# A change to a kernel

A Trainium2 kernel in raw Bass. Each change is traced through the code before it is run; then its result is given, and at the end why.

## The inputs

The reference program's inputs, by name, type and shape:

~~~text
x: float32 [3125, 128]
src: int32 [103125]
dst: int32 [103125]
edge_attr_32: float32 [103125, 32]
L0_gnn_Wq: float32 [256, 128]
L0_gnn_bq: float32 [256]
L0_gnn_Wk: float32 [256, 128]
L0_gnn_bk: float32 [256]
L0_gnn_Wv: float32 [256, 128]
L0_gnn_bv: float32 [256]
L0_gnn_We: float32 [256, 32]
L0_gnn_Wskip: float32 [128, 128]
L0_gnn_bskip: float32 [128]
L0_gnn_ln1_g: float32 [128]
L0_gnn_ln1_b: float32 [128]
L0_gnn_W1: float32 [256, 128]
L0_gnn_b1: float32 [256]
L0_gnn_W2: float32 [128, 256]
L0_gnn_b2: float32 [128]
L0_gnn_ln2_g: float32 [128]
L0_gnn_ln2_b: float32 [128]
L1_gnn_W0: float32 [128, 256]
L1_gnn_as0: float32 [4, 64]
L1_gnn_ad0: float32 [4, 64]
L1_gnn_b0: float32 [256]
L1_gnn_W1: float32 [256, 256]
L1_gnn_as1: float32 [4, 64]
L1_gnn_ad1: float32 [4, 64]
L1_gnn_b1: float32 [256]
L1_gnn_W2: float32 [256, 128]
L1_gnn_as2: float32 [4, 32]
L1_gnn_ad2: float32 [4, 32]
L1_gnn_b2: float32 [128]
L2_gnn_base_w_src: float32 [128, 128]
L2_gnn_spline_w_src: float32 [128, 128, 11]
L2_gnn_base_w_dst: float32 [128, 128]
L2_gnn_spline_w_dst: float32 [128, 128, 11]
L2_gnn_double_attn: float32 [1, 4, 32]
L2_gnn_bias: float32 [128]
L2_gnn_prelu_a: float32 []
L3_gnn_Wq: float32 [4, 128, 32]
L3_gnn_Wk: float32 [4, 128, 32]
L3_gnn_Wv: float32 [4, 128, 32]
~~~

## The kernel

This version passes the check below. Parts that the changes do not touch are left out, as marked.

~~~python
from contextlib import ExitStack
import numpy as np
import concourse.bass as bass
from concourse import mybir
F32 = mybir.dt.float32
I32 = mybir.dt.int32
BF16 = mybir.dt.bfloat16
ALU = mybir.AluOpType
ACT = mybir.ActivationFunctionType
X = mybir.AxisListType.X
P = 128
N = 3125
E = 103125
# ... lines 14 to 22 left out
GE = 2 * P
CT = 24
GC = CT // 2
NGR = (E + NB * (GE - 1)) // GE
SIZES = [GC] * 34 + [7, 6, 6]
NCH = len(SIZES)
BASE = [sum(SIZES[:k]) for k in range(NCH + 1)]
SHORT = [k for k in range(NCH) if SIZES[k] < GC]
FULL = SHORT[0]
RG = 6
RB = 2
QK = 4
QN = QK * P
# ... lines 36 to 38 left out
HALO = GE + 2
EPAIRS = E + 1 + GE + 2
ROW = CT + 2
assert BASE[NCH] == NGR and QN >= -(-NGR // RG) * RG and SHORT == list(range(FULL, NCH)) and SIZES == sorted(SIZES)[::-1]
# ... lines 43 to 49 left out
    def sb(self, name, shape, dt=F32, stack=None):
        return (stack or self.keep).enter_context(self.nc.sbuf_tensor(name, shape, dt))
    def dram(self, name, shape, dt=F32):
        return self.nc.dram_tensor(name, shape, dt, kind="Internal").ap()
class Phase:
# ... lines 55 to 64 left out
    def sb(self, name, shape, dt=F32):
        return self.stack.enter_context(self.nc.sbuf_tensor(f"{self.name}_{name}", shape, dt))
    def ps(self, name, shape, dt=F32):
        return self.stack.enter_context(self.nc.psum_tensor(f"{self.name}_{name}", shape, dt))
# ... lines 69 to 76 left out
class Chain:
# ... lines 78 to 80 left out
    def begin(self, i):
# ... lines 82 to 84 left out
        elif isinstance(i, int):
# ... lines 86 to 106 left out
def bcast(ap, shape, axis):
    return ap.unsqueeze(axis).to_broadcast(shape)
def prepare(c, T, x_in, heads_in, dst_rows, pairs, W, table):
    nc = c.nc
    ph = Phase(c, "prep")
# ... lines 112 to 115 left out
    i_grp = ph.sb("i_grp", [P, QK], I32)
    j128 = ph.sb("j128", [P, 1])
    qid = ph.sb("qid", [P, QK])
    heads_i = ph.sb("heads_i", [NB, EROWS], I32)
    heads = ph.sb("heads", [NB, EROWS])
    junk = ph.sb("junk", [NB, EROWS])
    before = ph.sb("before", [NB, 1])
    tile_f = ph.sb("tile_f", [NB, 1])
    tile_i = ph.sb("tile_i", [NB, 1], I32)
    row_i = ph.sb("row_i", [NB, P], I32)
    row_f = ph.sb("row_f", [NB, P])
    inside = ph.sb("inside", [NB, 1])
    begin = ph.sb("begin", [NB, 1])
    beginB = ph.sb("beginB", [NB, P])
    S = ph.sb("S", [P, NB + 1])
    cnt = ph.sb("cnt", [P, NB])
    ng_i = ph.sb("ng_i", [P, NB], I32)
    ng = ph.sb("ng", [P, NB])
    one25 = ph.sb("one25", [P, NB])
    qinc = ph.sb("qinc", [P, NB])
    qst = ph.sb("qst", [P, NB])
    D = ph.sb("D", [P, NB])
    dD = ph.sb("dD", [P, NB])
    ge = ph.sb("ge", [P, QK, NB])
    geD = ph.sb("geD", [P, QK, NB])
    blk1 = ph.sb("blk1", [P, QK])
    e0r = ph.sb("e0r", [P, QK])
    e0 = ph.sb("e0", [P, QK])
    e0i = ph.sb("e0i", [P, QK], I32)
    blk128 = ph.sb("blk128", [P, QK])
    gp = ph.sb("gp", [P, QK, HALO, 2], I32)
# ... lines 147 to 153 stand in the diff
    meta = ph.sb("meta", [P, QK, 6])
    meta_row = ph.sb("meta_row", [1, QN, 6])
    firsts = ph.sb("firsts", [1, NCH])
    pt = ph.ps("pt", [P, 8, 512])
    node_in = NodeIn(c, T, ph, pt, W, table)
    d_pen = c.dram("d_pen", [2 * QN, P + 1])
    d_meta = c.dram("d_meta", [QN, 6])
    def cols(tab, half):
        return tab.rearrange("p (q u) -> p q u", u=2)[:, :, half]
    with nc.Block() as block:
        @block.gpsimd
        def _(g):
            g.iota(i_col[:], [[P, 1]], base=0, channel_multiplier=1).then_inc(s("iotas"), 1)
            g.iota(i_blk[:], [[P, 1]], base=0, channel_multiplier=P).then_inc(s("iotas"), 1)
            g.iota(i_row[:], [[1, P]], base=0, channel_multiplier=0).then_inc(s("iotas"), 1)
            g.iota(i_grp[:], [[P, QK]], base=0, channel_multiplier=1).then_inc(s("iotas"), 1)
            g.memset(T.ident[:], 0.0).then_inc(s("blank"), 1)
            g.memset(T.pen[:], 0.0).then_inc(s("pen_blank"), 1)
            g.wait_ge(s("blank"), 1)
            g.affine_select(out=T.ident[:], in_=T.ident[:], compare_op=ALU.not_equal, fill=1.0, base=0,
                            pattern=[[-1, P]], channel_multiplier=1).then_inc(s("masks"), 1)
            g.wait_ge(s("tile_ready"), 1)
            g.indirect_dma_start(out=row_i[:], out_offset=None, in_=dst_rows[:, :],
                                 in_offset=bass.IndirectOffsetOnAxis(ap=tile_i[:], axis=0)
                                 ).then_inc(s("row_in"), 16)
            g.wait_ge(s("e0i"), 1)
            for k in range(QK):
# ... lines 181 to 184 left out
        def _(sp):
# ... lines 186 to 191 left out
            sp.wait_ge(s("rel_b"), 1)
            sp.dma_start(T.d_rel.rearrange("(k q) e -> q k e", k=QK), rel_b[:]).then_inc(s("rel_out"), 16)
            sp.wait_ge(s("penf"), 1)
            rows = d_pen.rearrange("(k q u) e -> u q k e", k=QK, u=2)
# ... lines 196 to 198 left out
            sp.dma_start(d_meta.rearrange("(k q) o -> q k o", k=QK), meta[:]).then_inc(s("meta_out"), 16)
            sp.wait_ge(s("pen_out"), 32)
            sp.wait_ge(s("pen_blank"), 1)
            for h in range(4):
                sp.dma_start(T.pen[h * ROW:h * ROW + CT, 0:FULL, :],
                             d_pen[0:FULL * CT, :].rearrange("(c t) e -> t c e", t=CT)).then_inc(s("pen_in"), 16)
                for k in SHORT:
                    sp.dma_start(T.pen[h * ROW:h * ROW + 2 * SIZES[k], k, :],
                                 d_pen[2 * BASE[k]:2 * BASE[k + 1], :]).then_inc(s("pen_in"), 16)
# ... lines 208 to 214 left out
        def _(pe):
            pe.wait_ge(s("masks"), 1)
            pe.wait_ge(s("beginB"), 1)
            pe.transpose(pt[:, 7, 0:NB], beginB[:], T.ident[0:NB, 0:NB]).then_inc(s("begin_ps"), 1)
            pe.wait_ge(s("weights_in"), 48)
            node_in.tensor(pe, 0)
            for n, (tag, of) in enumerate((("relf", relf), ("srcf", srcf), ("later", later))):
                pe.wait_ge(s(tag), 1)
                for u in range(2):
                    bank = 5 + (2 * n + u) % 3
                    if 2 * n + u >= 2:
                        pe.wait_ge(s("cols"), 2 * n + u - 2)
                    for k in range(QK):
                        last = pe.transpose(pt[:, bank, k * P:(k + 1) * P], of[:, k, u * P:(u + 1) * P], T.ident[:])
                    last.then_inc(s("cols_ps"), 1)
            node_in.tensor(pe, 1)
            pe.wait_ge(s("firsts"), 1)
            pe.wait_ge(s("cols"), 6)
            pe.matmul(pt[:, 5, 0:NCH], T.ones[:], firsts[:], start=True, stop=True).then_inc(s("firsts_ps"), 1)
            for i in range(2, NG):
                node_in.tensor(pe, i)
        @block.vector
        def _(v):
            ch = Chain(v, s("dve"))
            ch.begin(0)
            v.memset(T.xs[:, NB - 1, :], 0.0).then_inc(s("x_pad"), 1)
            v.memset(T.ones[:], 1.0)
            v.memset(T.one[:], 1.0)
            v.memset(one25[:], 1.0)
            v.memset(T.pent[:], LOW)
            v.wait_ge(s("iotas"), 4)
            v.tensor_copy(j128[:], i_blk[:])
            v.tensor_copy(T.iota[:], i_row[:])
            v.tensor_copy(T.pid[:], i_col[:])
            v.wait_ge(s("masks"), 1)
# ... lines 250 to 255 stand in the diff
            ch.link(v.tensor_scalar(junk[:], heads[:], j128[0:NB, :], 0.0, ALU.is_lt, ALU.add, accum_out=before[:]))
            ch.link(v.tensor_scalar(tile_f[:], before[:], -1.0, 0.0, ALU.add, ALU.max))
            v.tensor_copy(tile_i[:], tile_f[:]).then_inc(s("tile_ready"), 1)
            v.wait_ge(s("row_in"), 16)
            ch.link(v.tensor_copy(row_f[:], row_i[:]))
            ch.link(v.tensor_scalar(junk[:, 0:P], row_f[:], j128[0:NB, :], 0.0, ALU.is_lt, ALU.add, accum_out=inside[:]))
            ch.link(v.scalar_tensor_tensor(begin[:], tile_f[:], float(P), inside[:], ALU.mult, ALU.add))
            v.tensor_copy(beginB[:], begin[:].to_broadcast([NB, P])).then_inc(s("beginB"), 1)
            v.memset(S[:, NB:NB + 1], float(E))
            v.wait_ge(s("begin_ps"), 1)
            ch.link(v.tensor_copy(S[:, 0:NB], pt[:, 7, 0:NB]))
            ch.link(v.tensor_tensor(cnt[:], S[:, 1:NB + 1], S[:, 0:NB], ALU.subtract))
            ch.link(v.tensor_scalar(cnt[:], cnt[:], float(GE - 1), None, ALU.add))
            ch.link(v.tensor_copy(ng_i[:], cnt[:]))
            ch.link(v.tensor_single_scalar(ng_i[:], ng_i[:], GE.bit_length() - 1, ALU.arith_shift_right))
            ch.link(v.tensor_copy(ng[:], ng_i[:]))
            ch.link(v.tensor_tensor_scan(qinc[:], one25[:], ng[:], 0.0, ALU.mult, ALU.add))
            ch.link(v.tensor_tensor(qst[:], qinc[:], ng[:], ALU.subtract))
            v.tensor_tensor(ge[:], bcast(qst[:], [P, QK, NB], 1), bcast(qid[:], [P, QK, NB], 2), ALU.is_le)
            ch.link(v.scalar_tensor_tensor(D[:], qst[:], -float(GE), S[:, 0:NB], ALU.mult, ALU.add))
            v.tensor_copy(dD[:, 0:1], D[:, 0:1])
            ch.link(v.tensor_tensor(dD[:, 1:NB], D[:, 1:NB], D[:, 0:NB - 1], ALU.subtract))
            v.tensor_reduce(blk1[:], ge[:], X, ALU.add)
            ch.link(v.tensor_tensor(geD[:], ge[:], bcast(dD[:], [P, QK, NB], 1), ALU.mult))
            ch.link(v.tensor_reduce(e0r[:], geD[:], X, ALU.add))
            ch.link(v.scalar_tensor_tensor(e0[:], qid[:], float(GE), e0r[:], ALU.mult, ALU.add))
# ... lines 282 to 286 left out
            v.nop(nofuse=True).then_inc(s("meta"), 1)
# ... lines 288 to 291 left out
            v.wait_ge(s("edges_in"), QK * 16)
            ch.link(v.tensor_copy(dstf[:], gp[:, :, :, 1]))
            v.tensor_tensor(relf[:], dstf[:, :, 1:GE + 1], bcast(blk128[:], [P, QK, GE], 2), ALU.subtract
                            ).then_inc(s("relf"), 1)
            v.wait_ge(s("relf"), 1)
            v.tensor_scalar(rel_b[:], relf[:], 255.0, None, ALU.min).then_inc(s("rel_b"), 1)
            v.tensor_copy(srcf[:], gp[:, :, 1:GE + 1, 0]).then_inc(s("srcf"), 1)
            ch.link(v.tensor_tensor(newf[:], dstf[:, :, 1:GE + 2], dstf[:, :, 0:GE + 1], ALU.not_equal))
            v.tensor_scalar(penf[:], newf[:], LOW, None, ALU.mult).then_inc(s("penf"), 1)
            v.tensor_scalar(later, newf[:, :, 0:GE], 0.0, NEG, ALU.is_equal, ALU.mult).then_inc(s("later"), 1)
# ... lines 302 to 312 left out
            for k in SHORT:
                v.tensor_copy(firsts[:, k:k + 1], T.rel[0:1, 2 * BASE[k]:2 * BASE[k] + 1])
# ... lines 315 to 317 left out
            v.tensor_copy(T.blk[:], meta_row[:, :, 0])
            v.tensor_copy(T.e0[:], meta_row[:, :, 1])
            for d in range(2):
                at = 1 - d
                whole = meta_row[:, 0:BASE[FULL], 2 + 2 * d:4 + 2 * d].rearrange("p (c g) o -> p c g o", g=GC)
                v.tensor_copy(T.pent[:, 0:FULL, d, at:CT + at].rearrange("p c (g u) -> p c g u", u=2), whole)
                for k in SHORT:
                    n = 2 * SIZES[k]
                    v.tensor_copy(T.pent[:, k, d, at:n + at].rearrange("p (g u) -> p g u", u=2),
                                  meta_row[:, BASE[k]:BASE[k + 1], 2 + 2 * d:4 + 2 * d])
                    v.memset(T.pent[:, k, d, n + at:CT + at], 0.0)
            v.wait_ge(s("firsts_ps"), 1)
            v.tensor_scalar(T.chosen[:], pt[:, 5, 0:NCH], T.pid[:], None, ALU.is_equal).then_inc(s("chosen"), 1)
            for i in range(2, NG):
                node_in.vector(v, in_ch, i)
        @block.scalar
        def _(a):
            for i in range(NG):
                node_in.scalar(a, i)
            a.wait_ge(s("h_out"), 16 * NG)
    ph.close()
def message_pass(c, T, name, kind, H, C, W, F, table, nd, acc, attr=None, att=None, ring=None, own_to=None):
    nc = c.nc
    ph = Phase(c, name)
    s = ph.sem
    gat, conv, dot, gatv2 = [kind == k for k in ("gat", "conv", "dot", "gatv2")]
# ... lines 344 to 350 stand in the diff
    offT = ph.sb("offT", [P, 2, 2 * P], BF16)
    EXB, SCB = {"gat": (2, 4), "conv": (2, 3), "dot": (3, 3), "gatv2": (3, 3)}[kind]
    ixb = ph.sb("ixb", [P, RING, CT], I32)
    lg = ph.sb("lg", [P, RING if conv else 1, HT])
    shrink = ph.sb("shrink", [P, H])
    ex_ps = ph.ps("ex_ps", [P, 4 if conv else EXB, 512])
    sc_ps = ph.ps("sc_ps", [P, SCB, 512])
    mx_ps = ph.ps("mx_ps", [P, 512])
    if not conv:
        off = ph.sb("off", [P, 2, 2, P], BF16)
    if gatv2:
        z = ph.sb("z", [P, 2, 2, F])
        raw = ph.sb("raw", [P, H * CT])
        inval = ph.sb("inval", [P, CT])
        top1 = ph.sb("top1", [P, 1])
        most = ph.sb("most", [1, 4])
        delta = ph.sb("delta", [1, 2])
        both = ph.sb("both", [P, 2])
    else:
        low = ph.sb("low", [P, HT])
        shrink_log = ph.sb("shrink_log", [P, H])
        fwd, bwd, whole = [ph.sb(n, [HT, P]) for n in ("fwd", "bwd", "whole")]
        runs = ph.sb("runs", [1, 2, HT + 1])
        into = ph.sb("into", [HT, 2])
        delta = ph.sb("delta", [1, H])
        passes = ph.sb("passes", [1, 2, HT])
        pen = ph.sb("pen", [HT, P + 1])
        V_T, ROWS, INTO, WHOLE, DELTA = 0, P, 352, 360, 480
        row_of = lambda d: mx_ps[0:1, ROWS + d * HT:ROWS + (d + 1) * HT]
    by_head = lambda ap: ap.rearrange("p (h t) -> p h t", h=H)
# ... lines 381 to 393 left out
    if conv:
# ... lines 395 to 400 left out
    with nc.Block() as block:
        @block.gpsimd
        def _(gp):
            for ch in range(NCH):
                r = ch % RING
                gp.wait_ge(s("ix"), ch + 1)
                for g in range(SIZES[ch]):
                    if ch >= RING:
                        gp.wait_ge(s("scat"), BASE[ch - RING] + g + 1)
                    gp.nop(nofuse=True)
                    for u in range(2):
                        t = 2 * g + u
                        width = P if conv else W
                        gp.indirect_dma_start(out=ring[:, r, t, 0:width], out_offset=None, in_=table[:, :],
                                              in_offset=bass.IndirectOffsetOnAxis(ap=ixb[:, r, t:t + 1], axis=0)
                                              ).then_inc(s(f"got{r * GC + g}"), 16)
        @block.sync
        def _(sp):
            def landed(ch):
                for g in range(SIZES[ch]):
                    sp.wait_ge(s(f"got{ch % RING * GC + g}"), 32 * (ch // RING) + 32)
                sp.nop(nofuse=True).then_inc(s("chunk_in"), 1)
            def numbers(k):
                behind(sp, s("ohT"), RG * (k - RB + 1))
                sp.dma_start(rel_row[:, k % RB].rearrange("p g e -> p (g e)"),
                             T.d_rel[RG * k:RG * (k + 1), :].rearrange("g e -> (g e)").partition_broadcast(P)
                             ).then_inc(s(f"rel_in{k % RB}"), 16)
            def attributes(ch, r, g):
                n = BASE[ch] + g
                first = sp.value_load(T.e0[0:1, bass.ds(n, 1)], min_val=0, max_val=E)
                if ch >= RING:
                    sp.wait_ge(s("scat"), BASE[ch - RING] + g + 1)
                sp.dma_start(ring[:, r, 2 * g:2 * g + 2, P:P + 32],
                             attr[bass.ds(first, GE), :].rearrange("(u p) f -> p u f", p=P)
                             ).then_inc(s(f"attr_in{r * GC + g}"), 16)
            def own_rows(i, to):
# ... lines 437 to 443 stand in the diff
                if gat and ch:
                    landed(ch - 1)
                if ch == RING and own_to is not None:
                    for i in range(NG):
                        own_rows(i, own_to)
            if gat:
                landed(NCH - 1)
            if kept is not None:
                for i in range(NG):
                    sp.wait_ge(s("scat"), BASE[NCH - RING + ((i + 1) * G - 1) // CT + 1])
# ... lines 454 to 462 stand in the diff
        @block.vector
        def _(v):
            mc = Chain(v, s("dve_max"), {"gat": 5, "dot": 2, "conv": 2, "gatv2": 6}[kind])
            def one_hot(i, g):
                m = BASE[i] + g
                for u in range(2):
                    last = v.tensor_scalar(oh[:, m % 4, u, :], T.iota[:], T.rel[:, bass.ds(m * 2 + u, 1)], None,
                                           ALU.is_equal)
                last.then_inc(s("oh"), 1)
            def logits(i, r, g, use, at):
                n = BASE[i] + g
                if conv and at == 0:
                    v.wait_ge(s(f"got{r * GC + g}"), 32 * use + 32)
                    v.wait_ge(s(f"attr_in{r * GC + g}"), 16 * use + 16)
                    behind(v, s("logits"), 2 * n)
                    for u in range(2):
                        t = 2 * g + u
                        v.wait_ge(s("ex"), 2 * n + u + 1)
                        for h in range(H):
                            last = v.scalar_tensor_tensor(junk[:, u, h, :], ring[:, r, t, :], 1.0,
                                                          ex_ps[:, 2 * (n % 2) + u, h * W:(h + 1) * W], ALU.mult, ALU.mult,
                                                          accum_out=lg[:, r, h * ROW + t:h * ROW + t + 1])
                        last.then_inc(s("logits"), 1)
                if dot:
                    val = prod[:, n % 2]
                    if at == 0:
# ... lines 489 to 491 left out
                        v.nop(nofuse=True)
# ... lines 493 to 501 left out
                if gatv2:
                    val = z[:, n % 2].rearrange("p u (h c) -> p u h c", h=H)
                    if at == 0:
# ... lines 505 to 507 left out
                        v.nop(nofuse=True)
# ... lines 509 to 522 left out
            def messages(i, r, g):
                if conv:
# ... lines 525 to 528 left out
                if gatv2:
                    rows = rows.rearrange("p u (h c) -> p u h c", h=H)
                    val = rows[:, :, :, 0:C]
                    v.tensor_tensor(val, val, rows[:, :, :, C:].to_broadcast([P, 2, H, C]), ALU.mult
# ... lines 533 to 537 left out
            def add(i, g):
                m = BASE[i] + g
                block_of = v.value_load(T.blk[0:1, bass.ds(m, 1)], min_val=0, max_val=NB - 1)
                v.wait_ge(s("scat"), m + 1)
                v.nop(nofuse=True)
# ... lines 543 to 545 left out
            def shrink_sums(ch):
                v.wait_ge(s("shrink"), ch + 1)
                if gatv2:
                    v.wait_ge(s("added"), BASE[ch] + SCB)
                    v.tensor_scalar(acc, acc, shrink[:, 0:1], None, ALU.mult).then_inc(s("shrunk"), 1)
                else:
                    block_of = v.value_load(T.blk[0:1, bass.ds(BASE[ch], 1)], min_val=0, max_val=NB - 1)
                    v.nop(nofuse=True)
                    v.wait_ge(s("added"), BASE[ch] + SCB)
# ... lines 555 to 557 left out
            def node_maxima(ch, r, at):
                base = leaky[:] if gat else lg[:, r if conv else 0, :]
                v_T = mx_ps[0:HT, V_T:V_T + P]
                ct = 2 * SIZES[ch]
                if at == -1:
                    mc.begin(ch)
                    if ct < CT:
                        for of in [leaky[:], own[:]] if gat else []:
                            v.memset(by_head(of)[:, :, ct:CT], LOW)
                        v.memset(by_head(lg[:, r if conv else 0, :])[:, :, ct:CT], LOW).then_inc(s("short"), 1)
                        v.wait_ge(s("short"), ch - FULL + 1)
                    if gat:
                        v.wait_ge(s("chunk_in"), ch + 1)
                        v.wait_ge(s("ex"), BASE[ch + 1])
                        v.nop(nofuse=True)
# ... lines 573 to 583 left out
                        mc.link(v.tensor_tensor(tiles_in(own[:], ct), of[:, 1],
                                                bcast(T.flag[:, bass.ds(2 * BASE[ch], ct)], [P, H, ct], 1), ALU.add))
                        v.tensor_tensor(tiles_in(lg[:, 0, :], ct), tiles_in(leaky[:], ct), tiles_in(own[:], ct), ALU.max
                                        ).then_inc(s("by_v"), 1)
                    if dot:
                        v.wait_ge(s("logits"), BASE[ch + 1])
                        v.nop(nofuse=True)
                        v.scalar_tensor_tensor(tiles_in(lg[:, 0, :], ct), tiles_in(raw, ct), NEG_SLOPE, tiles_in(raw, ct),
                                               ALU.mult, ALU.max).then_inc(s("by_v"), 1)
                if at == 1:
                    v.wait_ge(s("v_T"), ch + 1)
                    v.wait_ge(s("passes"), 2 * ch + 2)
                    v.nop(nofuse=True)
# ... lines 597 to 599 left out
                if at == 3:
                    v.wait_ge(s("rows_T"), ch + 1)
                    v.nop(nofuse=True)
# ... lines 603 to 606 left out
                if at == 5:
                    v.wait_ge(s("into_T"), ch + 1)
                    v.nop(nofuse=True)
# ... lines 610 to 614 left out
                if at == 7:
                    v.wait_ge(s("whole_T"), ch + 1)
                    v.nop(nofuse=True)
# ... lines 618 to 623 left out
                if at == 9:
                    v.wait_ge(s("delta_all"), ch + 1)
                    v.nop(nofuse=True)
                    coming = lg[0:1, (r + 1) % RING if conv else 0, :]
# ... lines 628 to 630 left out
            def all_maximum(ch, at):
                if at == -1:
                    mc.begin(ch)
                    ct = 2 * SIZES[ch]
                    mc.link(v.tensor_scalar(inval[:, 0:ct], T.rel[:, bass.ds(2 * BASE[ch], ct)], P - 0.5, NEG,
                                            ALU.is_gt, ALU.mult))
                    v.wait_ge(s("logits"), BASE[ch + 1])
                    behind(v, s("p"), ch)
                    v.nop(nofuse=True)
# ... lines 640 to 650 left out
                if at == 3:
                    v.wait_ge(s("delta_all"), ch + 1)
                    v.nop(nofuse=True)
                    v.tensor_copy(both[:], mx_ps[:, P:P + 2]).then_inc(s("low"), 1)
            def step(i, r, use, reads, maxima, sums_, before):
# ... lines 656 to 658 left out
                if conv and sums_:
# ... lines 660 to 662 left out
                for g in range(GC):
                    if conv and g + 1 < summed:
# ... lines 665 to 672 left out
                        add(i - 3, SIZES[i - 3] - 2 + g)
                    if 2 <= g < summed:
                        add(i - 2, g - 2)
                    if g < read:
                        logits(i, r, g, use, 2)
                    if maxima:
                        part(g)
                    if g == 1 and sums_:
                        shrink_sums(i - 2)
            if gat:
                v.memset(leaky[:], LOW)
                v.memset(own[:], LOW)
            if not gatv2:
                v.memset(lg[:], LOW)
            v.memset(acc, 0.0).then_inc(s("added"), SCB)
            if conv:
                v.memset(ring[:, :, :, W - 1:W], 1.0)
            if gatv2:
                v.memset(most[:], LOW).then_inc(s("blank"), 1)
            else:
                v.memset(runs[:], LOW).then_inc(s("blank"), 1)
            v.wait_ge(s("blank"), 1)
            steps(v, step)
            add(NCH - 1, SIZES[NCH - 1] - 2)
            add(NCH - 1, SIZES[NCH - 1] - 1)
# ... lines 698 to 703 stand in the diff
                mine = nd[:, bass.ds(block_of, 1), :].rearrange("p o w -> p (o w)")
                pe.wait_ge(s("ohT"), n + 1)
                pe.nop(nofuse=True)
                if gat:
                    for u in range(2):
                        t = 2 * g + u
# ... lines 710 to 715 stand in the diff
                    width = P if dot else F
                    for u in range(2):
# ... lines 718 to 723 stand in the diff
                        pe.nop(nofuse=True)
                        pe.matmul(ex_ps[:, 2 * (n % 2) + u, 0:F], ohT[:, n % OHB, u, :], mine, start=True, stop=True
                                  ).then_inc(s("ex"), 1)
            def scatter(i, r, g):
                m = BASE[i] + g
                pe.wait_ge(s("oh"), m + 1)
                pe.wait_ge(s("msg"), m + 1)
                pe.wait_ge(s("added"), m + 1)
                pe.nop(nofuse=True)
                for u in range(2):
                    rows = msgs[:, m % 2, u, :] if conv else ring[:, r, 2 * g + u, W - F:W]
                    last = pe.matmul(sc_ps[:, m % SCB, 0:F], oh[:, m % 4, u, :], rows, start=(u == 0), stop=(u == 1))
                last.then_inc(s("scat"), 1)
            def node_maxima(ch, r, at):
                if at == 0:
                    if conv:
                        pe.wait_ge(s("logits"), 2 * BASE[ch + 1])
                        if ch >= FULL:
                            pe.wait_ge(s("short"), ch - FULL + 1)
                    else:
                        pe.wait_ge(s("by_v"), ch + 1)
                    behind(pe, s("shrink_log"), ch)
                    pe.nop(nofuse=True)
                    pe.transpose(mx_ps[0:HT, V_T:V_T + P], lg[:, r if conv else 0, :], T.ident[:]).then_inc(s("v_T"), 1)
                if at == 2:
                    pe.wait_ge(s("ends"), 2 * ch + 2)
                    pe.nop(nofuse=True)
                    pe.transpose(row_of(0), fwd[:, P - 1:P], T.turn[0:HT, 0:HT])
                    pe.transpose(row_of(1), bwd[:, 0:1], T.ident[0:HT, 0:HT]).then_inc(s("rows_T"), 1)
                if at == 4:
                    pe.wait_ge(s("runs"), 2 * ch + 2)
                    pe.nop(nofuse=True)
                    pe.transpose(mx_ps[0:HT, INTO:INTO + 1], runs[:, 0, 0:HT], T.ident[0:1, 0:1])
                    pe.transpose(mx_ps[0:HT, INTO + 1:INTO + 2], runs[:, 1, 1:HT + 1], T.ident[0:1, 0:1]
                                 ).then_inc(s("into_T"), 1)
                if at == 6:
                    pe.wait_ge(s("whole"), ch + 1)
                    pe.nop(nofuse=True)
                    pe.transpose(mx_ps[:, WHOLE:WHOLE + HT], whole[:], T.ident[0:HT, 0:HT]).then_inc(s("whole_T"), 1)
                if at == 8:
                    pe.wait_ge(s("delta"), ch + 1)
                    pe.nop(nofuse=True)
                    pe.matmul(mx_ps[:, DELTA:DELTA + H], T.ones[:], delta[:], start=True, stop=True
                              ).then_inc(s("delta_all"), 1)
            def all_maximum(ch, at):
                if at == 0:
                    pe.wait_ge(s("by_v"), ch + 1)
                    pe.nop(nofuse=True)
                    pe.transpose(mx_ps[0:1, 0:P], top1[:], T.ident[:]).then_inc(s("v_T"), 1)
                if at == 2:
                    pe.wait_ge(s("delta"), ch + 1)
                    pe.nop(nofuse=True)
                    pe.matmul(mx_ps[:, P:P + 2], T.ones[:], delta[:], start=True, stop=True).then_inc(s("delta_all"), 1)
            def step(i, r, use, reads, maxima, sums_, before):
                read = SIZES[i] if reads else 0
                summed = SIZES[i - 2] if sums_ else 0
                if reads and not gat:
                    expand(i, r, 0, use)
                for g in range(GC):
                    if not gat and g + 1 < read:
                        expand(i, r, g + 1, use)
                    if g < summed:
                        scatter(i - 2, (r + 1) % RING, g)
                    if maxima:
                        if gatv2:
                            all_maximum(i - 1, g)
                        else:
# ... lines 791 to 805 stand in the diff
                    last = a.activation(off[:, m % 2, u, :], T.iota[:], ACT.Abs, bias=T.rel[:, bass.ds(m * 2 + u, 1)],
                                        scale=-1.0)
                last.then_inc(s("off"), 1)
            def one_hots(i, g, reads, sums_):
                n, m = BASE[i] + g if reads else None, BASE[i - 2] + g if sums_ else None
                if reads:
                    turned_one_hot(i, g)
                if sums_ and not conv:
                    one_hot(m)
                if reads:
                    a.wait_ge(s("offT"), n + 1)
                    behind(a, s("ex"), (2 if conv else 1) * (n - OHB + 1))
                    a.nop(nofuse=True)
                    a.activation(ohT[:, n % OHB].rearrange("p u e -> p (u e)"), offT[:, n % 2, :], ACT.Relu, bias=T.one[:],
                                 scale=-1.0).then_inc(s("ohT"), 1)
                if sums_ and not conv:
                    a.wait_ge(s("off"), m + 1)
                    behind(a, s("scat"), m - 3)
                    a.nop(nofuse=True)
                    a.activation(oh[:, m % 4], off[:, m % 2], ACT.Relu, bias=T.one[:], scale=-1.0).then_inc(s("oh"), 1)
            def messages(i, r, g):
                m = BASE[i] + g
                if g == 0:
                    a.wait_ge(s("p"), i + 1)
                behind(a, s("scat"), m - 1)
                a.nop(nofuse=True)
                for u in range(2):
                    t = 2 * g + u
                    for h in range(H):
                        last = a.activation(msgs[:, m % 2, u, h * W:(h + 1) * W], ring[:, r, t, :], ACT.Copy,
                                            scale=p_sb[:, r, h * ROW + t:h * ROW + t + 1])
                last.then_inc(s("msg"), 1)
            def indices(ch, r):
                a.copy(ixb[:, r, 0:2 * SIZES[ch]], T.src[:, bass.ds(2 * BASE[ch], 2 * SIZES[ch])]).then_inc(s("ix"), 1)
            def tile_passes(ch):
                a.copy(pen[:], T.pen[0:HT, bass.ds(ch, 1), :].rearrange("p o e -> p (o e)")).then_inc(s("passes"), 1)
                a.copy(passes[:].rearrange("p d (h t) -> p d h t", h=H),
                       T.pent[:, bass.ds(ch, 1), :, :].rearrange("p o d t -> p (o d) t").unsqueeze(2)
                       .to_broadcast([1, 2, H, ROW])).then_inc(s("passes"), 1)
            def weights(ch, r):
                ct = 2 * SIZES[ch]
                if gat:
                    a.wait_ge(s("low"), 2 * ch + 1)
                    a.nop(nofuse=True)
# ... lines 850 to 854 left out
                a.nop(nofuse=True)
                if gatv2:
                    a.activation(ring[:, r, 0:ct, :].rearrange("p t (h c) -> p t h c", h=H)[:, :, :, C],
                                 lg[:, 0, 0:H * ct].rearrange("p (t h) -> p t h", h=H), ACT.Exp,
                                 bias=both[:, 0:1]).then_inc(s("p"), 1)
# ... lines 860 to 866 left out
            def shrinks(ch):
                a.wait_ge(s("shrink_log"), ch + 1)
                a.nop(nofuse=True)
                a.activation(shrink[:], shrink_log[:], ACT.Exp).then_inc(s("shrink"), 1)
            def step(i, r, use, reads, maxima, sums_, before):
                read = SIZES[i] if reads else 0
                summed = SIZES[i - 2] if sums_ else 0
                for g in range(GC):
                    one_hots(i, g, g < read, g < summed)
                    if conv and g < summed:
# ... lines 877 to 888 left out
class Dense:
    def __init__(self, c, T, name, acc=None, ph=None, pt=None):
        self.c, self.T, self.nc = c, T, c.nc
        self.ph = ph or Phase(c, name)
        self.s, self.sb = self.ph.sem, self.ph.sb
        self.pt = self.ph.ps("pt", [P, 8, 512]) if pt is None else pt
# ... lines 895 to 903 left out
    def norm_vector(self, v, ch, i, src, out, tag, relu=False, gain=None, shift=None):
# ... lines 905 to 908 left out
        v.nop(nofuse=True)
# ... lines 910 to 932 left out
class NodeIn:
    def __init__(self, c, T, ph, pt, W, table):
        self.d = Dense(c, T, "in", ph=ph, pt=pt)
        self.T, self.W, self.s, self.pt, self.table = T, W, ph.sem, pt, table
        sb = ph.sb
# ... lines 938 to 953 left out
    def tensor(self, pe, i):
        s, pt = self.s, self.pt
        pe.wait_ge(s("h"), i + 1)
        for j in range(G):
            last = pe.transpose(pt[:, j, 0:P], self.h[:, j, :], self.T.ident[:])
# ... lines 959 to 1009 left out
def node_after_conv(c, T, W, acc, table):
    H, C, HC = 2, 160, 256
    ph = Phase(c, "conv_out")
    s, sb = ph.sem, ph.sb
    pt = ph.ps("pt", [P, 8, 512])
# ... lines 1015 to 1039 left out
    with c.nc.Block() as block:
# ... lines 1041 to 1061 left out
        def _(v):
            ch = Chain(v, s("dve"))
            ch.begin(0)
            def attention(i):
                mine = acc[:, blocks(i)]
                reuse(v, s("aggT_ps"), i)
                ch.link(v.tensor_scalar(den[:], mine[:, :, :, C], 1e-16, 2.0, ALU.add, ALU.mult))
                ch.link(v.reciprocal(rden[:], den[:]))
                v.tensor_tensor(agg[:], mine[:, :, :, 0:P], bcast(rden[:], [P, G, H, P], 3), ALU.mult)
                v.tensor_tensor(att[:, :, 0:66].rearrange("p g (h c) -> p g h c", h=H), mine[:, :, :, P:],
# ... lines 1072 to 1098 left out
            def last_norms(i):
# ... lines 1100 to 1111 left out
                v.nop(nofuse=True).then_inc(s("x1"), 1)
# ... lines 1113 to 1118 left out
            v.memset(att[:, :, 66], 1.0).then_inc(s("one"), 1)
            v.wait_ge(s("one"), 1)
            attention(0)
            v.wait_ge(s("weights_in"), 16 * n_loads)
            v.tensor_tensor(passing[:], w["wskip"][:], T.ident[:], ALU.add).then_inc(s("passing"), 1)
# ... lines 1124 to 1135 left out
        def _(pe):
            def turn_sums(i):
# ... lines 1138 to 1140 left out
                for j in range(G):
                    for m in range(2):
                        pe.transpose(pt[:, j, m * P:(m + 1) * P], agg[:, j, m, :], T.ident[:])
                    last = pe.transpose(pt[0:67, j, 2 * P:3 * P], att[:, j, :], T.ident[:])
# ... lines 1145 to 1153 left out
            def turn_h1(i):
                pe.wait_ge(s("h1"), i + 1)
                for j in range(G):
                    last = pe.transpose(pt[:, j // 4, j % 4 * P:(j % 4 + 1) * P], h1[:, j, :], T.ident[:])
# ... lines 1158 to 1174 left out
            def turn_h(i):
                pe.wait_ge(s("h"), i + 1)
                for j in range(4):
                    pe.transpose(pt[:, 7, j * P:(j + 1) * P], h[:, j, :], T.ident[:])
                pe.transpose(pt[:, 6, P:2 * P], h[:, 4, :], T.ident[:]).then_inc(s("hT_ps"), 1)
# ... lines 1180 to 1204 left out
        def _(a):
# ... lines 1206 to 1213 left out
            def next_h(i):
                a.wait_ge(s("shift3"), i + 1)
                for j in range(G):
                    last = a.activation(h[:, j, :], T.xs[:, i * G + j, :], ACT.Relu, bias=shift3[:, j:j + 1],
                                        scale=std[:, 2, j:j + 1])
                last.then_inc(s("h"), 1)
            def take_up(i):
                a.wait_ge(s("up_ps"), i + 1)
                for m in range(2):
                    a.activation(up[:, m, 0:4, :], pt[:, m, :].rearrange("p (g n) -> p g n", g=4), ACT.Identity,
                                 bias=w["b1"][:, m:m + 1])
                    last = a.activation(up[:, m, 4, :], pt[:, 2, m * P:(m + 1) * P], ACT.Identity, bias=w["b1"][:, m:m + 1])
# ... lines 1226 to 1232 left out
            a.wait_ge(s("one"), 1)
# ... lines 1234 to 1253 left out
def with_self_loop(v, ch, i, acc, own, loop_part, total, rden, H, C):
    grp = acc[:, i * G:(i + 1) * G]
    mine = own[:, i * G:(i + 1) * G, :].rearrange("p g (h c) -> p g h c", h=H)
    ch.link(v.tensor_tensor(loop_part[:], mine[:, :, :, 0:C + 1], grp[:, :, :, C + 1:C + 2].to_broadcast([P, G, H, C + 1]),
# ... lines 1258 to 1261 left out
def node_between_gats(c, T, W, name, bias_n, w_n, as_n, ad_n, HC, acc, ring, table):
    H, C = 4, 64
    CO = HC // H
    ph = Phase(c, name)
    s, sb = ph.sem, ph.sb
    pt = ph.ps("pt", [P, 8, 512])
    acc = acc.rearrange("p b (h c) -> p b h c", h=H)
    w = sb("w", [P, 2, HC + 8])
    bias = sb("bias", [P, 2])
# ... lines 1271 to 1283 left out
    with c.nc.Block() as block:
        @block.sync
        def _(sp):
# ... lines 1287 to 1289 left out
            sp.dma_start(bias[:], W[bias_n]).then_inc(s("bias_in"), 16)
# ... lines 1291 to 1297 left out
        def _(gp):
            for i in range(NG):
                mine = own[:, blocks(i), :].rearrange("p g (h c) -> p g h c", h=H)
                behind(gp, s("o"), i - 1)
                gp.tensor_tensor(total[:, i % 2], mine[:, :, :, 0:C + 1],
                                 acc[:, blocks(i), :, C + 1:C + 2].to_broadcast([P, G, H, C + 1]), ALU.mult
                                 ).then_inc(s("loops"), 1)
        @block.vector
        def _(v):
# ... lines 1307 to 1319 left out
            last.then_inc(s("one"), 1)
# ... lines 1321 to 1328 left out
        def _(pe):
            def turn(i):
                pe.wait_ge(s("o"), i + 1)
                reuse(pe, s("hT"), i)
                for j in range(G):
                    for m in range(2):
                        to = pt[:, 5 + m, j * P:(j + 1) * P] if j < 4 else pt[:, 7, m * P:(m + 1) * P]
                        last = pe.transpose(to, o[:, i % 2, j, m * P:(m + 1) * P], T.ident[:])
# ... lines 1337 to 1351 left out
        def _(a):
            def take_turned(i):
                a.wait_ge(s("hT_ps"), i + 1)
                behind(a, s("xp_ps"), i - 1)
                for m in range(2):
                    a.activation(hT[:, i % 2, m, 0:4, :], pt[:, 5 + m, :].rearrange("p (g n) -> p g n", g=4), ACT.Relu,
                                 bias=bias[:, m:m + 1])
                    last = a.activation(hT[:, i % 2, m, 4, :], pt[:, 7, m * P:(m + 1) * P], ACT.Relu, bias=bias[:, m:m + 1])
# ... lines 1360 to 1367 left out
            a.wait_ge(s("one"), 1)
# ... lines 1369 to 1387 left out
def node_kan(c, T, W, acc, own, table, att):
    H, C = 4, 32
    HC = H * (C + 1)
    ph = Phase(c, "kan")
    s, sb = ph.sem, ph.sb
    pt = ph.ps("pt", [P, 8, 512])
# ... lines 1394 to 1414 left out
    with c.nc.Block() as block:
# ... lines 1416 to 1425 left out
        def _(gp):
            def self_loops(i):
                mine = own[:, blocks(i), :].rearrange("p g (h c) -> p g h c", h=H)
                reuse(gp, s("x2"), i)
                gp.tensor_tensor(total[:], mine[:, :, :, 0:C + 1],
                                 acc[:, blocks(i), :, C + 1:C + 2].to_broadcast([P, G, H, C + 1]), ALU.mult
# ... lines 1432 to 1509 left out
        def _(pe):
            def turn(i):
                pe.wait_ge(s("h"), i + 1)
                reuse(pe, s("hT"), i)
                for j in range(G):
                    last = pe.transpose(pt[:, 5 + j // 4, j % 4 * P:(j % 4 + 1) * P], T.hs[:, i * G + j, :], T.ident[:])
# ... lines 1516 to 1534 left out
        def _(a):
            ch = Chain(a, s("act"))
            ch.begin(0)
            def next_h(i):
                a.wait_ge(s("shift"), i + 1)
                for j in range(G):
                    last = a.activation(T.hs[:, i * G + j, :], T.xs[:, i * G + j, :], ACT.Relu, bias=shift[:, j:j + 1],
                                        scale=std[:, j:j + 1])
# ... lines 1543 to 1546 left out
            def features(i):
# ... lines 1548 to 1552 left out
                a.activation(ex[:], hT[:], ACT.Exp, scale=-1.0).then_inc(s("ex"), 1)
                for b in range(BASES):
                    last = a.activation(far[:, b, :], hT[:], ACT.Abs, bias=knots[:, b:b + 1], scale=1.0 / STEP)
                ch.link(last)
            def squares(n):
                j = n % G
                behind(a, s("splines"), n - 2)
                ch.link(a.activation(near2[:, n % 3], far[:, :, j * P:(j + 1) * P], ACT.Relu, bias=two[:], scale=-1.0))
                a.nop(nofuse=True).then_inc(s("near2"), 1)
                a.activation(cube2[:, n % 3], near2[:, n % 3], ACT.Square, scale=6.0 ** -0.5).then_inc(s("square2"), 1)
                a.wait_ge(s("near1"), n + 1)
                a.activation(cube1[:, n % 2], near1[:, n % 2], ACT.Square, scale=(4.0 / 6.0) ** 0.5).then_inc(s("square1"), 1)
# ... lines 1565 to 1585 left out
def node_after_kan(c, T, W, acc, table):
# ... lines 1587 to 1590 left out
    bias = d.sb("bias", [P, P])
# ... lines 1592 to 1602 left out
    with c.nc.Block() as block:
        @block.sync
        def _(sp):
            sp.dma_start(w[:], W["L3_w"]).then_inc(s("weights_in"), 16)
            sp.dma_start(bias[:], W["L2_bias"].partition_broadcast(P)).then_inc(s("weights_in"), 16)
# ... lines 1608 to 1614 left out
        def _(v):
            ch = Chain(v, s("dve"))
            v.memset(val[:, :, :, C], 1.0).then_inc(s("one"), 1)
            v.wait_ge(s("weights_in"), 48)
            def body(i):
# ... lines 1620 to 1626 left out
                ch.link(v.tensor_tensor(o3[:], o2[:], bcast(bias[:], [P, G, P], 1), ALU.add))
# ... lines 1628 to 1636 left out
        def _(pe):
            pe.wait_ge(s("weights_in"), 48)
            def body(i):
                pe.wait_ge(s("h"), i + 1)
                reuse(pe, s("qvk"), i)
                for j in range(G):
                    last = pe.transpose(pt[:, j, 3 * P:4 * P], h[:, j, :], T.ident[:])
# ... lines 1644 to 1650 left out
        def _(a):
            a.wait_ge(s("one"), 1)
# ... lines 1653 to 1665 left out
    ph = Phase(c, "out")
# ... lines 1667 to 1680 left out
                                    bcast(rden[:], [P, NB, H, C], 3), ALU.mult))
            v.tensor_tensor(res[:], T.xs[:], o[:], ALU.add).then_inc(s("res"), 1)
        @block.sync
        def _(sp):
            sp.wait_ge(s("res"), 1)
            sp.dma_start(out[0:(NB - 1) * P, :].rearrange("(b p) f -> p b f", p=P), res[:, 0:NB - 1, :]
                         ).then_inc(s("stored"), 16)
            sp.dma_start(out[(NB - 1) * P:N, :], res[0:N - (NB - 1) * P, NB - 1, :]).then_inc(s("stored"), 16)
            sp.wait_ge(s("stored"), 32)
    ph.close()
class Tables:
    pass
def build(nc, A, out):
    c = Ctx(nc)
    T = Tables()
    T.ident = c.sb("ident", [P, P])
    T.ones = c.sb("ones", [1, P])
    T.iota = c.sb("iota", [P, P])
    T.turn = c.sb("turn", [4 * ROW, 4 * ROW])
    T.pid = c.sb("pid", [P, 1])
    T.one = c.sb("one", [P, 1])
    T.xs = c.sb("xs", [P, NB, P])
    T.hs = c.sb("hs", [P, NB, P])
    T.src = c.sb("src", [P, 2 * QN], I32)
    T.rel = c.sb("rel", [P, 2 * QN])
    T.flag = c.sb("flag", [P, 2 * QN])
# ... lines 1707 to 1712 stand in the diff
    T.d_rel = c.dram("d_rel", [QN, GE], BF16)
    tab = {w: c.dram(f"tab{w}", [NP_, w]) for w in (128, 264, 136, 132, 260)}
    sums = ExitStack()
    acc = c.sb("acc322", [P, NB, 322], stack=sums)
    nodes = ExitStack()
    T.nd322 = c.sb("nd322", [P, NB, 322], stack=nodes)
    prepare(c, T, A["x"], A["heads"], A["dst_rows"], A["pairs"], A, tab[128])
    message_pass(c, T, "conv", "conv", 2, 160, 161, 322, tab[128], T.nd322[:], acc[:], attr=A["attr"])
    nodes.close()
    node_after_conv(c, T, A, acc[:], tab[264])
    sums.close()
    acc = c.sb("acc264", [P, NB * 272])
    att = c.sb("att", [P, P])
    sums_of = lambda f: acc[:, 0:NB * f].rearrange("p (b f) -> p b f", f=f)
    for n, after in (("gat0", ("mid0", "L1_b0", "L1_W1", "L1_as1", "L1_ad1", 256)),
                     ("gat1", ("mid1", "L1_b1", "L1_W2", "L1_as2", "L1_ad2", 128))):
        with ExitStack() as kept:
            ring = c.sb(f"{n}_ring", [P, RING * CT, 264], stack=kept)
            message_pass(c, T, n, "gat", 4, 64, 264, 264, tab[264], T.nd24[:], sums_of(264), ring=ring[:])
            node_between_gats(c, T, A, *after, sums_of(264), ring[:], tab[264 if n == "gat0" else 136])
    spare = acc[:, NB * 136:].rearrange("p (b f) -> p b f", f=136)
    message_pass(c, T, "gat2", "gat", 4, 32, 136, 136, tab[136], T.nd24[:], sums_of(136), own_to=spare)
    T.nd = c.sb("nd", [P, NB, 132])
    node_kan(c, T, A, sums_of(136), spare, tab[132], att)
    message_pass(c, T, "gatv2", "gatv2", 4, 32, 132, 132, tab[132], T.nd[:], sums_of(132), att=att)
    node_after_kan(c, T, A, sums_of(132), tab[260])
# ... lines 1739 to 1741 left out
def arrange(inputs):
# ... lines 1743 to 1751 left out
    ea = np.zeros((E + GE, 32), a["edge_attr_32"].dtype)
# ... lines 1753 to 1794 left out
~~~

## The check

Each version is built for the chip and then run in the instruction-level simulator with its race detector on. The run must end, and the outputs must be finite and agree with the reference within bounds. A version can fail by a data race, a semaphore race, a deadlock, NaN or inf, wrong values, a read of memory that it has not written, or a refusal by the build. The simulator fills memory that was never written with NaN and refuses most reads of bytes that still belong to an earlier tile. The race detector takes semaphore waits and drains, with what follows from them, as order. Queue order serves between TensorE's matmuls and transposes, except in the row-tile case below; on another engine it does not order a compute instruction's write after an earlier compute instruction's read, whatever the distance. It also counts as data races, when nothing orders them, two engines on one PSUM bank and 32-partition quadrant, reads included; two matmuls from different row tiles of one tiling mode into one bank and quadrant; and two Pool instructions in which different Q7 cores both read or both write the same 16 partitions, the cores being counted from each operand's start partition. A wait on an engine's compute instruction covers its earlier compute instructions. Most reads of SBUF or PSUM bytes last written under another tensor's name are refused, padding included.

## Change 1, to the kernel above

~~~diff
--- before.py
+++ after.py
@@ -147,7 +147,7 @@
     dstf = ph.sb("dstf", [P, QK, HALO])
     relf = ph.sb("relf", [P, QK, GE])
     srcf = ph.sb("srcf", [P, QK, GE])
-    rel_b = ph.sb("rel_b", [P, QK, GE], BF16)
+    rel_b = T.rel_b
     newf = ph.sb("newf", [P, QK, GE + 1])
     penf = ph.sb("penf", [P, QK, GE + 1])
     later = dstf[:, :, 0:GE]
@@ -250,6 +250,7 @@
             by_head = lambda ap: ap[0:4 * ROW, 0:4 * ROW].rearrange("p (h t) -> p h t", h=4)
             v.tensor_copy(by_head(T.turn)[:, :, 1:ROW], by_head(T.ident)[:, :, 0:ROW - 1])
             v.tensor_copy(by_head(T.turn)[:, :, 0], by_head(T.ident)[:, :, ROW - 1])
+            v.tensor_copy(T.unit[:], T.ident[:])
             v.tensor_copy(qid[:], i_grp[:])
             v.wait_ge(s("heads_in"), 16)
             ch.link(v.tensor_copy(heads[:], heads_i[:]))
@@ -344,7 +345,10 @@
     HT = H * ROW
     kept = ring
     ring = ph.sb("ring", [P, RING, CT, W]) if kept is None else kept.rearrange("p (r t) w -> p r t w", r=RING)
-    rel_row = ph.sb("rel_row", [P, RB, RG, 2 * P], BF16)
+    if conv:
+        rel_row = ph.sb("rel_row", [P, RB, RG, 2 * P], BF16)
+    else:
+        rel_ps = ph.ps("rel_ps", [P, 2, 2 * P])
     OHB = 2 if conv else 4
     ohT = ph.sb("ohT", [P, OHB, 2, P], BF16 if gat else F32)
     oh = ph.sb("oh", [P, 4, 2, P])
@@ -437,7 +441,7 @@
                 sp.dma_start(to[:, i * G:(i + 1) * G, :], rows_of(table, i)).then_inc(s("own_in"), 16)
             for ch in range(NCH):
                 for g in range(SIZES[ch]):
-                    if (BASE[ch] + g) % RG == 0:
+                    if conv and (BASE[ch] + g) % RG == 0:
                         numbers((BASE[ch] + g) // RG)
                     if conv:
                         attributes(ch, ch % RING, g)
@@ -454,9 +458,9 @@
                     own_rows(i, kept[:, OWN_AT:])
             if gat:
                 sp.wait_ge(s("own_in"), 16 * NG)
-            for b in range(RB):
-                sp.wait_ge(s(f"rel_in{b}"), 16 * len(range(b, -(-NGR // RG), RB)))
             if conv:
+                for b in range(RB):
+                    sp.wait_ge(s(f"rel_in{b}"), 16 * len(range(b, -(-NGR // RG), RB)))
                 for b in range(SLOTS):
                     uses = [ch for ch in range(b // GC, NCH, RING) if SIZES[ch] > b % GC]
                     sp.wait_ge(s(f"attr_in{b}"), 16 * len(uses))
@@ -698,6 +702,11 @@
             v.wait_ge(s("added"), NGR + SCB)
         @block.tensor
         def _(pe):
+            def spread(n):
+                if n < NGR:
+                    mine = T.unit[:, n % P:n % P + 1].to_broadcast([P, P])
+                    pe.matmul(rel_ps[:, n % 2, :], mine, T.rel_b[:, n // P, :], start=True, stop=True
+                              ).then_inc(s("spread"), 1)
             def expand(i, r, g, use):
                 n = BASE[i] + g
                 block_of = pe.value_load(T.blk[0:1, bass.ds(n, 1)], min_val=0, max_val=NB - 1)
@@ -710,6 +719,7 @@
                         at = t % 12 * 24
                         last = pe.matmul(ex_ps[:, t // 12, at:at + 24], ohT[:, n % OHB, u, :], mine, start=True, stop=True)
                     last.then_inc(s("ex"), 1)
+                    spread(n + 2)
                 if dot or gatv2:
                     behind(pe, s("prod" if dot else "z"), n - EXB + 1)
                     pe.nop(nofuse=True)
@@ -718,6 +728,7 @@
                         last = pe.matmul(ex_ps[:, n % EXB, u * width:(u + 1) * width], ohT[:, n % OHB, u, :],
                                          mine[:, 0:width], start=True, stop=True)
                     last.then_inc(s("ex"), 1)
+                    spread(n + 2)
                 if conv:
                     for u in range(2):
                         behind(pe, s("logits"), 2 * n - 3 + u)
@@ -791,15 +802,23 @@
                             node_maxima(i - 1, (r - 1) % RING, g)
                     if gat and g < read:
                         expand(i, r, g, use)
+            if not conv:
+                spread(0)
+                spread(1)
             steps(pe, step)
         @block.scalar
         def _(a):
             def turned_one_hot(i, g):
                 n = BASE[i] + g
-                if n % RG == 0:
-                    a.wait_ge(s(f"rel_in{n // RG % RB}"), 16 * (n // RG // RB) + 16)
+                if conv:
+                    if n % RG == 0:
+                        a.wait_ge(s(f"rel_in{n // RG % RB}"), 16 * (n // RG // RB) + 16)
+                    numbers = rel_row[:, n // RG % RB, n % RG, :]
+                else:
+                    a.wait_ge(s("spread"), n + 1)
+                    numbers = rel_ps[:, n % 2, :]
                 a.nop(nofuse=True)
-                a.activation(offT[:, n % 2, :], rel_row[:, n // RG % RB, n % RG, :], ACT.Abs, bias=T.pid[:],
+                a.activation(offT[:, n % 2, :], numbers, ACT.Abs, bias=T.pid[:],
                              scale=-1.0).then_inc(s("offT"), 1)
             def one_hot(m):
                 for u in range(2):
@@ -1707,6 +1726,8 @@
     T.blk = c.sb("blk", [1, QN], I32)
     T.e0 = c.sb("e0", [1, QN], I32)
     T.chosen = c.sb("chosen", [P, NCH])
+    T.rel_b = c.sb("rel_b", [P, QK, GE], BF16)
+    T.unit = c.sb("unit", [P, P], BF16)
     T.pen = c.sb("pen", [4 * ROW, NCH + 1, P + 1])
     T.pent = c.sb("pent", [1, NCH + 1, 2, ROW])
     T.nd24 = c.sb("nd24", [P, NB, 24], BF16)
~~~

### Trace

1. The hunks, in order.
- `rel_b` becomes `T.rel_b`, a kept SBUF tile [128, 4, 256] bf16.
- `T.unit` gets a VectorE copy of `T.ident`.
- `rel_row` stays for conv only; other kinds get PSUM `rel_ps` [128, 2, 256] fp32.
- `numbers(...)` DMAs are issued for conv only.
- The final `rel_in{b}` waits move under `if conv`.
- New `spread(n)`: a matmul into `rel_ps[:, n % 2, :]`, incrementing `spread`.
- `spread(n + 2)` follows the gat expand.
- `spread(n + 2)` follows the dot/gatv2 expand.
- `spread(0)` and `spread(1)` precede the steps; `turned_one_hot` waits on `spread` and reads `rel_ps`.
- `build` allocates `T.rel_b` and `T.unit`.

2. PSUM space. `rel_ps` is 2 × 256 × 4 = 2048 bytes per partition, exactly one bank's worth. For gat, `ex_ps` 2 + `sc_ps` 4 + `mx_ps` 1 + `rel_ps` 1 = 8 banks. For dot and gatv2, 3 + 3 + 1 + 1 = 8. Conv has 4 + 3 + 1 = 8 and no `rel_ps`. All fit. The other PSUM tensors are whole banks, so with all 8 used `rel_ps` lies in a single bank: slot 0 at bytes 0..1023, slot 1 at bytes 1024..2047, both on all 128 partitions.

3. SBUF space. The kept tiles grow by 4 × 256 × 2 = 2048 bytes for `T.rel_b` and 256 bytes for `T.unit`. Non-conv passes drop `rel_row`, 2 × 6 × 256 × 2 = 6144 bytes, a net saving. `prepare` grows by 256 bytes; the conv pass and the node phases grow by 2304. The totals cannot be formed, since many allocations are left out.

4. Who writes the new names? `T.rel_b` is written whole by `v.tensor_scalar(rel_b[:], relf[:], 255.0, None, ALU.min)` in `prepare`, now under the kept name. The DMA to `T.d_rel` still waits `s("rel_b")`. `T.unit` is copied after `v.wait_ge(s("masks"), 1)`, which follows the `affine_select` on `T.ident`. Its VectorE neighbours write `T.turn` and `qid`, different tensors, and it reads nothing they write. The first readers of `T.unit` are matmuls in the gat0 pass, several blocks later; the `Phase` lines between the blocks are left out.

5. Values. NGR = 34 × 12 + 19 = 427. `T.d_rel.rearrange("(k q) e -> q k e", k=QK)` puts group n = k × 128 + q at partition q, index k. `spread(n)` uses column `n % P` of the identity repeated 128 times as the stationary operand, so lhsT[p, m] is 1 where p = n % 128. The output row m is then `T.rel_b[n % 128, n // 128, :]` on every partition. For n = 0 that is (0, 0), for n = 200 (72, 1), for n = 426 (42, 3), with 3 < QK. This equals the old broadcast row of `d_rel`. The bf16 values times 0 or 1 are exact in fp32, and all rows are written finite numbers.

6. Legality of the operands. Both matmul inputs are bf16 in SBUF, the output is 256 fp32 columns inside one bank, K = M = 128. Column offsets count elements, so bf16 alignment holds. ScalarE may read PSUM and writes `offT` in SBUF. The stationary operand has a column step of 0. The Trainium skill's page "TensorE: Matmul & The Clock Gate" gives a step range for fast weight load that contains 0; whether the builder accepts a broadcast stationary operand the Trainium skill does not say. This stays an open risk of refusal.

7. Accumulation bits. Each `spread` has `start=True, stop=True` and overwrites its 256 columns. Clearing the bank's bits leaves the other slot's data readable, and no group accumulates in this bank, so the numbers survive.

8. Semaphore `spread`. It is incremented only by TensorE matmuls, in order 0, 1, then n + 2 from expand n for n + 2 < 427, in total 427. ScalarE waits `n + 1`, at most 427. Matmuls complete in program order, so each value has one meaning. A cycle? `spread(n + 2)` needs `ohT >= n + 1`, which needs `spread >= n + 1`, already supplied by the prologue or expand n − 2. ScalarE's one-hot for group n needs expand n − 2, which TensorE issues two groups earlier. The removed waits were SP's `behind(sp, s("ohT"), ...)` and the `rel_in` waits, which guarded only `rel_row`, now absent for these kinds. No deadlock appears in the printed lines.

9. Slot reuse by address. `spread(n + 2)` overwrites slot n % 2, which the Abs activation of group n read. `expand` begins with `pe.wait_ge(s("ohT"), n + 1)`, and `ohT` is incremented by a later ScalarE activation that itself waited `offT >= n + 1`. So the overwrite follows the read, and byte-level reuse is closed by that wait.

10. Is the bank shared while two engines are unordered? The Trainium skill's page "PSUM — Partial Sum Buffer" states that two engines on one bank and quadrant collide even at disjoint columns. First trip of gat0:
- TensorE issues `spread(0)` into slot 0 and `spread(1)` into slot 1, back to back.
- ScalarE for n = 0 runs `a.wait_ge(s("spread"), 1)` and then reads slot 0.
- The value 1 is reached by `spread(0)` alone, so the read is ordered after it but not after `spread(1)`.
- `spread(1)` has no wait before it in the printed lines, so it is not ordered after the read either.
A TensorE write and a ScalarE read meet on the same bank, in all four quadrants, with no order.

11. Middle and last trips. For n = 200, ScalarE waits `spread >= 201` and reads slot 0. `spread(201)` writes slot 1 inside expand 199, which waits only `ohT >= 200`, the one-hot of group 199. The read of group 200 comes after that on ScalarE. Does a wait on `ex` hold it back? `behind(a, s("ex"), n - OHB + 1)` with OHB = 4 reached only `ex >= 196` for group 199, and `spread` is issued after the `ex` increment anyway. The pair is unordered again. For n = 426 `spread(427)` is skipped by `n < NGR`, so the last read is clean.

12. Weighing. The conv pass keeps its old path, and the values, counts and address reuse of the new path hold. A refusal for SBUF space or for the zero-step stationary operand would come first, but the printed lines do not establish either. The bank conflict of step 10 has no ordering wait on any schedule and arises at group 0 of gat0. The forecast is a data race: `spread(1)` writing `rel_ps` against ScalarE's read of the other half of the same bank.

Verdict before the run: it fails with a data race (chance of passing: 5 in 100).

### Result

The version failed with a data race.

~~~text
PsumBankConflict: PSUM bank conflict (core 0): Activation READ(gat0_rel_ps) and the earlier PE WRITE(gat0_rel_ps) both use PSUM bank 0, partitions 0-31, and nothing orders them: the earlier instruction is PE instruction #2440 and engine Activation is only synchronized with PE instructions through #2439.
Prior Instruction I-59601 :  PE Matmult out=[dt.float32@gat0_rel_ps_set+256:[[512, 128], [1, 256]]] in=[dt.bfloat16@rel_b_set:[[1024, 128], [1, 256]], dt.bfloat16@unit_set+1:[[128, 128], [0, 128]]] start_tensor_calc=True stop_tensor_calc=True tile_size=(128, 128) tile_position=(0, 0)  update:S[gat0_spread]++1
Current Instruction I-71376 : ACT Activation out=[dt.bfloat16@gat0_offT_set:[[512, 128], [1, 256]]] in=[dt.float32@gat0_rel_ps_set:[[512, 128], [1, 256]], dt.float32@pid_set:[[1, 128], [1, 1]], -1, 0] func=ActivationFunctionType.Abs  update:S[gat0_offT]++1
~~~

## Trying a fix

Step 10 found this: PE instruction #2440, writing `gat0_rel_ps` at +256, is `spread(1)`; Activation reads group 0's half, synchronized only through #2439, `spread(0)`. Waiting for both spreads supplies the missing order at every group and needs no extra bank.

~~~diff
--- before.py
+++ after.py
@@ -816,5 +816,5 @@
                     numbers = rel_row[:, n // RG % RB, n % RG, :]
                 else:
-                    a.wait_ge(s("spread"), n + 1)
+                    a.wait_ge(s("spread"), min(n + 2, NGR))
                     numbers = rel_ps[:, n % 2, :]
                 a.nop(nofuse=True)
~~~

Read n now follows `spread(n + 1)`; `spread(n + 2)` follows read n through `ohT`, and read n + 1 waits for it. At n = 425 and 426 the bound is 427, which is reached. ScalarE loses one group of lead, so group n needs expand n - 1; in gat that comes after a scatter and a maxima part. A cycle through left-out ScalarE lines, or a later hidden fault, is the remaining risk. PSUM stays at 8 banks. Chance of passing: 82 in 100.

The patched version passed the check.

The run confirms that `min(n + 2, NGR)` closes the conflict, and that the longer wait brings no deadlock or second fault; the patched version was not run on a chip. The one line serves both halves and all non-conv kinds, so the code shows no other place to mend. The patch cures the fault. It gives up the overlap of `spread(n + 1)` with ScalarE's read of group n, which one bank cannot allow; every part of the change stays.

## Why change 1 failed

The rule stands in the message and in the Trainium skill's page "PSUM — Partial Sum Buffer": two engines on one bank and quadrant need an order, even at disjoint columns. Before the change the numbers came by DMA into `rel_row` in SBUF, behind the `rel_in` waits, so this read touched no PSUM bank.

On a chip (not run), the same page says such an overlap raises `PSUM_COLLISION` and can give the reader wrong data.

The trace in hindsight. Step 10 decided it, and the run bore it out. Step 11's steady-state conflict follows from the printed lines, though the failing run stopped at the first conflict and some ScalarE lines are left out; the patched version's wait covers it too. Its `ex >= 196` rests on `behind`, which is left out. Step 9's order through `ohT` holds, and the patched version leans on it: with the longer wait it keeps `spread(n + 2)` between the reads of groups n and n + 1. Step 3 formed no total. The build accepted the kernel, which settles the space doubt and step 6's doubt over the zero-step operand, `[0, 128]` in the message, for the build; that settles nothing about the chip.

To carry over. When a double buffer is placed in PSUM, compute whether both slots fall in one 2 KiB bank and share a 32-partition quadrant; if they do, any two accesses to them there by different engines, reads included, must be ordered, whichever slot each uses.
